# Segmented state-space scan block with routed experts and gated mixing

A Trainium2 kernel in raw Bass, and a series of changes to it. Each change is traced through the code, then its result is given.

The first block loads and transforms the weights and prepares normalised tokens, routing weights `wd` and scan inputs. In the second block the Vector engine runs `ROUNDS` rounds of an `L`-step scan over 16 segments of each sequence in parallel, with the Tensor engine forming each step's product. Meanwhile, in a loop over `NB` tiles, the Tensor engine computes two expert layers, the Scalar engine applies `gelus` and `scale`, and Pool sums the experts into `acc` and forms `diff` and `base`. Counting semaphores, several raised in advance so that the first tile does not block, order the engines, and a `fallback` repeats the scan if the rounds do not agree. A last block multiplies the scan output by `factor`, adds `X` and stores the rows.

## The inputs

The reference program's inputs, by name, type and shape:

~~~text
L0_attn_x: float32 [8, 512, 128]
L0_attn_A: float32 [64, 64]
L0_attn_dt_A: float32 []
L0_attn_B_w: float32 [64, 128]
L0_attn_B_b: float32 [64]
L0_attn_C_w: float32 [64, 128]
L0_attn_C_b: float32 [64]
L0_attn_D_w: float32 [128, 64]
L0_attn_D_b: float32 [128]
L0_attn_conv_w: float32 [128, 1, 3]
L0_attn_conv_b: float32 [128]
L0_attn_gate_w: float32 [256, 128]
L0_attn_gate_b: float32 [256]
L0_attn_ln_in_g: float32 [128]
L0_attn_ln_in_b: float32 [128]
L0_attn_ln_st_g: float32 [64]
L0_attn_ln_st_b: float32 [64]
L0_ffn_ln_gamma: float32 [128]
L0_ffn_ln_beta: float32 [128]
L0_ffn_abel_w: float32 [128, 128]
L0_ffn_abel_b: float32 [128]
L0_ffn_moe_gate_w: float32 [128, 8]
L0_ffn_moe_gate_b: float32 [8]
L0_ffn_ew1: float32 [8, 128, 256]
L0_ffn_eb1: float32 [8, 256]
L0_ffn_ew2: float32 [8, 256, 128]
L0_ffn_eb2: float32 [8, 128]
L0_ffn_gens: float32 [3, 128, 128]
L0_ffn_gc_w: float32 [256, 1]
L0_ffn_gc_b: float32 [1]
~~~

## The kernel

This version passes the check below. Parts that the changes do not touch are left out, as marked.

~~~python
from contextlib import ExitStack
import concourse.bass as bass
from concourse import mybir
ALU = mybir.AluOpType
ACT = mybir.ActivationFunctionType
AX_X = mybir.AxisListType.X
F32 = mybir.dt.float32
BF16 = mybir.dt.bfloat16
F32R = mybir.dt.float32r
P = 128
EPS = 1e-5
SCALE_STEPS = 5
TAYLOR = 10
UNROLL = 8
SEG = 16
ROUNDS = 5
MAGIC_ROUNDS = 2
TOLERANCE = 1e-5
ROOT_TOLERANCE = 4e-3
ds = bass.ds
ROOT_SCALE = 0.375 ** 0.5
ROOT_MAGIC = float(0x5F3759DF - 3051435)
ROOT_LINEAR = -1.25 / ROOT_SCALE
ROOT_CONST = 1.875
def build(nc, I, out):
    NB, T, H = I["L0_attn_x"].shape
    S = I["L0_attn_A"].shape[0]
    E, _, F = I["L0_ffn_ew1"].shape
    NROT = I["L0_ffn_gens"].shape[0]
    K = F // P
    SUB = T // P
    NS = NB * SUB
    L = T // SEG
    assert NB * SEG == P and L % UNROLL == 0 and S == 64
    assert H == P and T % P == 0 and F % P == 0 and NROT + 1 == 4 and SUB == 4 and E == 8
    with ExitStack() as ctx:
        sems = {}
        def sem(name):
            if name not in sems:
                sems[name] = ctx.enter_context(nc.semaphore(name))
            return sems[name]
        def sb(name, shape, dt=F32):
            return ctx.enter_context(nc.sbuf_tensor(name, shape, dt))
        banks = [ctx.enter_context(nc.psum_tensor(f"bank{i}", [P, 512], F32)) for i in range(8)]
# ... lines 45 to 106 left out
        X = sb("X", [P, NS, P])
# ... lines 108 to 118 left out
        CT = xaT[:, :, 0:2 * P].rearrange("p b (m n) -> p b m n", n=P)
# ... lines 120 to 126 left out
        XE, XT, EX, ET = (ex[:, i * 512:(i + 1) * 512].rearrange("p (m n) -> p m n", m=4) for i in range(4))
# ... lines 128 to 131 left out
        def buf(i):
            return fx[:, i * 512:(i + 1) * 512].rearrange("p (s h) -> p s h", s=SUB)
# ... lines 134 to 138 left out
        N_W = 19
# ... lines 140 to 149 left out
        def per_expert(ap):
            return ap.unsqueeze(2).broadcast_to([P, NS, E])
        def split_product(pe, o, a, b, start=True, stop=True):
            pe.matmul(o, a[0], b[0], start=start, stop=False)
            pe.matmul(o, a[0], b[1], start=False, stop=False)
            return pe.matmul(o, a[1], b[0], start=False, stop=stop)
        def conv_tile(n):
            return xaT[:, n, :].rearrange("p (k n) -> p k n", k=SUB)
        with nc.Block() as front:
            @front.sync
            def _(sp):
                def load(dst, src, name="weights_loaded"):
                    sp.dma_start(dst, src).then_inc(sem(name), 16)
                def as_col(name):
                    return I[name].rearrange("(p a) -> p a", a=1)
                load(gens, I["L0_ffn_gens"].rearrange("m p n -> p m n"), "expm_loaded")
                load(A_in, I["L0_attn_A"], "expm_loaded")
                load(dt_row, I["L0_attn_dt_A"], "expm_loaded")
                load(gate_w[:, :, :], I["L0_attn_gate_w"].rearrange("(j p) h -> p j h", p=P), "matrices_loaded")
                load(BC_w[:, 0, :], I["L0_attn_B_w"], "matrices_loaded")
                load(BC_w[:, 1, :], I["L0_attn_C_w"], "matrices_loaded")
                load(D_w[:, 0, :], I["L0_attn_D_w"], "matrices_loaded")
                load(D_w[:, 1, :], I["L0_attn_D_w"], "matrices_loaded")
                load(ew2[:, :, :, :], I["L0_ffn_ew2"].rearrange("e (k p) d -> p e k d", p=P), "ew2_loaded")
                load(col["ln_in_g"], as_col("L0_attn_ln_in_g"))
                load(col["ln_in_b"], as_col("L0_attn_ln_in_b"))
                load(col["conv_b"], as_col("L0_attn_conv_b"))
                load(conv_w, I["L0_attn_conv_w"].rearrange("h a k -> h (a k)"))
                load(col["gate_b_in"], I["L0_attn_gate_b"][P:2 * P].rearrange("(p a) -> p a", a=1))
                load(col["ln_gamma"], as_col("L0_ffn_ln_gamma"))
                load(col["ln_beta"], as_col("L0_ffn_ln_beta"))
                load(col["B_b"][0:S], as_col("L0_attn_B_b"))
                for half in (slice(0, S), slice(S, P)):
                    load(col["ln_st_g"][half], as_col("L0_attn_ln_st_g"))
                    load(col["ln_st_b"][half], as_col("L0_attn_ln_st_b"))
                    load(C_b_col[half], as_col("L0_attn_C_b"))
                load(eb2[:, :], I["L0_ffn_eb2"])
                load(eb1_rows[:, :], I["L0_ffn_eb1"].rearrange("e (k p) -> (e k) p", p=P))
                load(gc_w_row, I["L0_ffn_gc_w"].rearrange("p a -> a p"))
                load(mgb_row, I["L0_ffn_moe_gate_b"].rearrange("(a p) -> a p", a=1))
                load(gc_b_row, I["L0_ffn_gc_b"].rearrange("(a p) -> a p", a=1))
                for i in range(3):
                    load(bias_in[i:i + 1, 0, :], I["L0_ffn_abel_b"].rearrange("(a p) -> a p", a=1), "biases_loaded")
                    load(bias_in[i:i + 1, 1, :], I["L0_attn_D_b"].rearrange("(a p) -> a p", a=1), "biases_loaded")
                    load(bias_in[i:i + 1, 2, :], I["L0_attn_gate_b"][0:P].rearrange("(a p) -> a p", a=1), "biases_loaded")
                load(abel_in[:, :], I["L0_ffn_abel_w"], "small_loaded")
                load(router_w[:, :], I["L0_ffn_moe_gate_w"], "small_loaded")
                load(ew1_in[:, :, :], I["L0_ffn_ew1"].rearrange("e d f -> d e f"), "ew1_loaded")
# ... lines 198 to 224 left out
                def split(high, low, value):
                    pool.tensor_copy(high, value).then_inc(sem("split_high"), 1)
                    parts.append(high)
                    pool.wait_ge(sem("split_high"), len(parts))
                    pool.tensor_tensor(low, value, high.bitcast(F32), ALU.subtract).then_inc(sem("split"), 1)
                def split_tile(n):
                    pool.wait_ge(sem("zT_used"), n + 1)
                    split(xf[:, 0, n, :], xf[:, 1, n, :], gi[:, n, :])
# ... lines 233 to 236 left out
                def bias_step(ins):
                    bias_steps.append(ins)
                    ins.then_inc(sem("bias_parts"), 1)
                    pool.wait_ge(sem("bias_parts"), len(bias_steps))
                def own(i, shape):
                    return ident[0:3, i:i + 1].unsqueeze(2).broadcast_to([3] + shape)
# ... lines 243 to 420 left out
            def _(act):
# ... lines 422 to 425 left out
                def ew2_copy(q):
                    act.wait_ge(sem("ew2_T"), q + 1)
                    act.copy(ew2T[:, 2 * q:2 * q + 2, :, :], banks[3 + q][:, :].rearrange("p (e k f) -> p e k f", e=2, k=K)).then_inc(sem("ew2T_copied"), 1)
                def affine(n):
                    act.wait_ge(sem("zT"), n + 1)
                    z = banks[7 * (n % 2)][:, :]
                    act.activation(xpad[:, n * SUB + 1:(n + 1) * SUB + 1, :], z.rearrange("p (k n) -> p k n", k=SUB), ACT.Identity,
                                   bias=col["ln_in_b"], scale=col["ln_in_g"]).then_inc(sem("affine"), 1)
                    act.activation(gi[:, n, :], z, ACT.Identity, bias=col["ln_beta"], scale=col["ln_gamma"]).then_inc(sem("zT_used"), 1)
                def conv_centre(i):
                    n = conv_order[i]
                    act.wait_ge(sem("affine"), n + 1)
                    act.activation(conv_tile(n), xpad[:, n * SUB + 1:(n + 1) * SUB + 1, :], ACT.Identity, bias=col["conv_b"], scale=conv_w1)\
                       .then_inc(sem("conv_centre"), 1)
                def gate(i):
                    act.wait_ge(sem("router"), conv_order[i] + 1)
                    act.wait_ge(sem("split"), conv_order[i] + 2)
                    act.wait_ge(sem("gate_in"), i + 1)
                    act.activation(gi[:, conv_order[i], :], banks[3 + i % 2][:, :], ACT.Tanh, scale=0.5, bias=half_gate_b).then_inc(sem("gate_read"), 1)
                def rotated_copy(q):
                    act.wait_ge(sem("ew2_rotated"), q + 1)
                    act.copy(ew2[:, 2 * q:2 * q + 2, :, :], banks[1 + q % 2][:, :].rearrange("p (e k f) -> p e k f", e=2, k=K))\
                       .then_inc(sem("ew2r_ready"), 1)
# ... lines 449 to 505 left out
                act.wait_ge(sem("margin"), 1)
                act.activation(tw, w1, ACT.Tanh, scale=0.5).then_inc(sem("margin_tanh"), 1)
                rotated_copy(3)
                act.wait_ge(sem("eb2_rotated"), 1)
# ... lines 510 to 516 left out
            def _(dve):
                steps = {"norm_step": 0, "matrix_step": 0, "routing_step": 0}
                def step(ins, name):
                    steps[name] += 1
                    ins.then_inc(sem(name), 1)
                    dve.wait_ge(sem(name), steps[name])
# ... lines 523 to 554 left out
                def gated(i):
                    n = conv_order[i]
                    dve.wait_ge(sem("gate_read"), i + 1)
                    dve.scalar_tensor_tensor(out=gi[:, n, :], in0=gi[:, n, :], scalar=1.0, in1=xaT[:, n, :], op0=ALU.add, op1=ALU.mult).then_inc(sem("gated"), 1)
                def B_copy(i):
                    g = group_order[i]
                    dve.wait_ge(sem("B_proj"), i + 1)
                    dve.tensor_tensor(Dv[:, g * 8:g * 8 + 8, :], banks[5 * (1 - i % 2)][:, :].rearrange("p (k n) -> p k n", n=S),
                                      bias_all[:, 2, :].unsqueeze(1).broadcast_to([P, 8, S]), ALU.add).then_inc(sem("B_copied"), 1)
                def norm_statistics(part):
                    if part == 0:
                        dve.wait_ge(sem("stats"), NB)
# ... lines 567 to 634 left out
                step(dve.tensor_scalar(row_mean[0:S], row_mean[0:S], 1.0 / S, None, ALU.mult), "matrix_step")
                dve.tensor_scalar(AbC[:, :], EX[0:S, 3, 0:S], row_mean[0:S], None, ALU.subtract).then_inc(sem("scan_matrix"), 1)
                dve.wait_ge(sem("rot23"), 1)
                dve.tensor_copy(R23[:, :], banks[1][:, 0:P]).then_inc(sem("rot23_copied"), 1)
# ... lines 639 to 645 left out
                step(dve.tensor_scalar(row_mean_b, row_mean_b, 1.0 / S, None, ALU.mult), "matrix_step")
                dve.tensor_scalar(B_wT[:, :], B_wT[:, :], row_mean_b, 0.5, ALU.subtract, ALU.mult).then_inc(sem("B_centred"), 1)
                gated(0)
                conv(3, 4)
# ... lines 650 to 676 left out
                largest(wd[:, :, :], m2, r_2, oh2[:, :, :])
                dve.tensor_tensor(w1, m1, m2, ALU.subtract).then_inc(sem("margin"), 1)
                B_copy(2)
                B_copy(3)
# ... lines 681 to 684 left out
                step(dve.tensor_tensor(oh2[:, :, :], oh2[:, :, :], per_expert(w2), ALU.mult), "routing_step")
                dve.tensor_tensor(wd[:, :, :], oh1, oh2[:, :, :], ALU.add).then_inc(sem("weights"), 1)
                dve.wait_ge(sem("B_copied"), 4)
                dve.wait_ge(sem("first_bias"), 1)
                dve.tensor_tensor(Dv[:, 0, :], Dv[:, 0, :], bias_all[:, 1, :], ALU.subtract)
        STEPS = ROUNDS * L
        TILE_STEPS = STEPS // NB
        HALVES = 4 * E
# ... lines 693 to 713 left out
        HALF = UNROLL // 2
        PER = L + 1
        BASE = ROUNDS * PER
        psY, psS, psF = banks[0][:, 0:S], banks[0][:, S:3 * S], banks[0][0:1, 3 * S:3 * S + P]
        psN, psN2, psK = banks[0][:, S:2 * S], banks[0][:, 2 * S:3 * S], banks[0][:, 5 * S:6 * S]
        I32 = mybir.dt.int32
        def state(r, k):
            return Wst[:, k, :] if r == ROUNDS - 1 else ring[:, k % UNROLL, :]
        def cubic(dve, out, z, y, name, count):
            dve.scalar_tensor_tensor(out=w_now, in0=z, scalar=ROOT_LINEAR, in1=z, op0=ALU.add, op1=ALU.mult).then_inc(sem("root_w"), 1)
            dve.wait_ge(sem("root_w"), count)
            dve.scalar_tensor_tensor(out=out, in0=w_now, scalar=ROOT_CONST, in1=y, op0=ALU.add, op1=ALU.mult).then_inc(sem(name), 1)
        def square(dve, q, prev):
            return dve.tensor_tensor_reduce(sqj[:, :], prev, prev, ROOT_SCALE / S, ROOT_SCALE * EPS, ALU.mult, ALU.add, q)
        def first_guess(dve, count):
            dve.tensor_scalar(y_now.bitcast(I32), q_now.bitcast(I32), -0.5, ROOT_MAGIC, ALU.mult, ALU.add).then_inc(sem("root_y"), 1)
            dve.wait_ge(sem("root_y"), count)
            dve.scalar_tensor_tensor(out=z_now, in0=y_now, scalar=y_now, in1=q_now, op0=ALU.mult, op1=ALU.mult).then_inc(sem("root_z"), 1)
            dve.wait_ge(sem("root_z"), count)
        def root(dve, r, k, prev):
            turn = r * L + k
            rho = Rho[:, k:k + 1]
            if r < MAGIC_ROUNDS:
                square(dve, q_now, prev).then_inc(sem("norm"), 1)
                dve.wait_ge(sem("norm"), turn)
                first_guess(dve, turn)
# ... lines 740 to 746 left out
        def vector_step(dve, r, k):
            turn = r * PER + k + 1
            prev = state(r, k - 1) if k else start_now
            dve.wait_ge(sem("state"), turn)
            dve.transpose(wT[:, :], prev).then_inc(sem("state_T"), 1)
            if k == 0:
                if r == ROUNDS - 1:
                    dve.wait_ge(sem("expert_bias"), 2 * NB // 2)
                dve.wait_ge(sem("product"), turn)
                dve.tensor_tensor(state(r, 0), psY, Dv[:, 0, :], ALU.add).then_inc(sem("state"), 1)
                return
            root(dve, r, k, prev)
            dve.wait_ge(sem("root"), r * L + k)
            dve.wait_ge(sem("product"), turn)
            dve.scalar_tensor_tensor(out=state(r, k), in0=psY, scalar=Rho[:, k:k + 1], in1=Dv[:, k, :],
                                     op0=ALU.mult, op1=ALU.add).then_inc(sem("state"), 1)
        def vector_boundary(dve, r):
            turn = (r + 1) * PER
            last = state(r, L - 1)
            dve.wait_ge(sem("state"), turn)
            root(dve, r, L, last)
            dve.wait_ge(sem("root"), (r + 1) * L)
            dve.tensor_scalar(ends[:, :], last, Rho[:, L:L + 1], None, ALU.mult).then_inc(sem("state_T"), 1)
            if MAGIC_ROUNDS - 1 <= r < ROUNDS - 1:
                dve.scalar_tensor_tensor(out=guess_scale[:, 1:], in0=Rho[:, 1:], scalar=ROOT_SCALE / S, in1=Rho[:, 1:], op0=ALU.mult, op1=ALU.mult)
                dve.scalar_tensor_tensor(out=guess_eps[:, 1:], in0=Rho[:, 1:], scalar=ROOT_SCALE * EPS, in1=Rho[:, 1:], op0=ALU.mult, op1=ALU.mult)\
                   .then_inc(sem("guess"), 1)
            dve.wait_ge(sem("product"), turn)
            if r < 2:
                dve.tensor_copy(kept_old if r == 0 else secant_y, psN2)
                if r == 1:
                    dve.tensor_copy(new_old, psN)
                dve.tensor_copy(start_now, psN).then_inc(sem("state"), 1)
            elif r < ROUNDS - 1:
                dve.wait_ge(sem("secant"), 7 * (r - 2) + 5)
                dve.tensor_tensor_reduce(sqk[:, :], secant_x, psN2, x_inverse, x_offset, ALU.mult, ALU.add, x_factor).then_inc(sem("secant"), 1)
                dve.tensor_tensor(secant_y, psN, new_old, ALU.subtract).then_inc(sem("secant"), 1)
                dve.wait_ge(sem("secant"), 7 * (r - 2) + 7)
                if r == 2:
                    dve.tensor_copy(new_old, psN)
                dve.wait_ge(sem("secant"), 7 * (r - 2) + 6)
                dve.scalar_tensor_tensor(out=start_now, in0=secant_y, scalar=x_factor, in1=psN, op0=ALU.mult, op1=ALU.add).then_inc(sem("state"), 1)
            else:
                dve.tensor_tensor(gaps[:, 0:S], psN, start_now, ALU.subtract).then_inc(sem("gap"), 1)
            if MAGIC_ROUNDS - 1 <= r < ROUNDS - 1:
                dve.wait_ge(sem("guess"), r - MAGIC_ROUNDS + 2)
        def secant_part(dve, r, k):
            if r not in (2, 3):
                return
            if k == 1 and r == 3:
                dve.tensor_copy(secant_y, psK).then_inc(sem("kept"), 1)
            elif k == 2:
                if r == 3:
                    dve.wait_ge(sem("kept"), 1)
                dve.tensor_tensor(secant_x, secant_y, kept_old, ALU.subtract).then_inc(sem("secant"), 1)
            elif k == 3:
                dve.wait_ge(sem("secant"), 7 * (r - 2) + 1)
                dve.tensor_tensor_reduce(sqk[:, :], secant_x, secant_x, 1.0, 1e-30, ALU.mult, ALU.add, x_square).then_inc(sem("secant"), 1)
            elif k == 4:
                dve.wait_ge(sem("secant"), 7 * (r - 2) + 2)
                dve.reciprocal(x_inverse, x_square).then_inc(sem("secant"), 1)
            elif k == 5:
                dve.tensor_tensor_reduce(sqk[:, :], secant_x, secant_y, 1.0, 0.0, ALU.mult, ALU.add, x_dot).then_inc(sem("secant"), 1)
            elif k == 6:
                dve.wait_ge(sem("secant"), 7 * (r - 2) + 4)
                dve.wait_ge(sem("secant"), 7 * (r - 2) + 3)
                dve.scalar_tensor_tensor(out=x_offset, in0=x_dot, scalar=-1.0, in1=x_inverse, op0=ALU.mult, op1=ALU.mult).then_inc(sem("secant"), 1)
            elif k == 7 and r == 2:
                dve.tensor_copy(kept_old, secant_y).then_inc(sem("kept_moved"), 1)
        def vector_check(dve):
            dve.tensor_scalar(gaps[:, S:S + L], z_all[:, 1:L + 1], TOLERANCE / ROOT_TOLERANCE / ROOT_SCALE, -TOLERANCE / ROOT_TOLERANCE, ALU.mult, ALU.add)\
               .then_inc(sem("gap"), 1)
            dve.memset(ends[:, :], 0.0).then_inc(sem("cleared"), 1)
            dve.wait_ge(sem("gap"), 2)
            dve.tensor_scalar(below[:, :], gaps[:, :], TOLERANCE, None, ALU.is_le).then_inc(sem("check"), 1)
            dve.wait_ge(sem("check"), 1)
            dve.scalar_tensor_tensor(out=gaps[:, :], in0=gaps[:, :], scalar=-TOLERANCE, in1=below[:, :], op0=ALU.is_ge, op1=ALU.mult).then_inc(sem("check"), 1)
            dve.wait_ge(sem("check"), 2)
            dve.tensor_reduce(close[:, 0:1], gaps[:, :], AX_X, ALU.min).then_inc(sem("close_col"), 1)
            dve.wait_ge(sem("close_row"), 1)
            dve.tensor_reduce(close1[:, 0:1], psF, AX_X, ALU.min).then_inc(sem("check"), 1)
            dve.wait_ge(sem("check"), 3)
            dve.tensor_copy(agreed[:, :], close1[:, 0:1]).then_inc(sem("agreed"), 1)
# ... lines 830 to 837 left out
        def tensor_boundary(pe, turn):
            pe.wait_ge(sem("state_T"), turn)
            pe.matmul(psN, shift[:, :], ends[:, :], start=True, stop=True)
            pe.matmul(psN2, shift2[:, :], ends[:, :], start=True, stop=True).then_inc(sem("product"), 1)
        def vector_round(dve, r):
            def step(turn, count, prev, u, d):
                dve.wait_ge(sem("state"), turn)
                dve.transpose(wT[:, :], prev).then_inc(sem("state_T"), 1)
                exact_root(count, prev, rs[:, u:u + 1])
                dve.wait_ge(sem("product"), turn)
                dve.scalar_tensor_tensor(out=ring[:, u, :], in0=psY, scalar=rs[:, u:u + 1], in1=d, op0=ALU.mult, op1=ALU.add)\
                   .then_inc(sem("state"), 1)
            def exact_root(count, prev, out):
                square(dve, q_now, prev).then_inc(sem("exact"), 1)
                dve.wait_ge(sem("exact"), 8 * count - 7)
                dve.tensor_scalar(y_now.bitcast(I32), q_now.bitcast(I32), -0.5, ROOT_MAGIC, ALU.mult, ALU.add).then_inc(sem("exact"), 1)
                dve.wait_ge(sem("exact"), 8 * count - 6)
                dve.scalar_tensor_tensor(out=z_now, in0=y_now, scalar=y_now, in1=q_now, op0=ALU.mult, op1=ALU.mult).then_inc(sem("exact"), 1)
                dve.wait_ge(sem("exact"), 8 * count - 5)
                dve.scalar_tensor_tensor(out=w_now, in0=z_now, scalar=ROOT_LINEAR, in1=z_now, op0=ALU.add, op1=ALU.mult).then_inc(sem("exact"), 1)
                dve.wait_ge(sem("exact"), 8 * count - 4)
                dve.scalar_tensor_tensor(out=x_dot, in0=w_now, scalar=ROOT_CONST, in1=y_now, op0=ALU.add, op1=ALU.mult).then_inc(sem("exact"), 1)
                dve.wait_ge(sem("exact"), 8 * count - 3)
                dve.scalar_tensor_tensor(out=z_now, in0=x_dot, scalar=x_dot, in1=q_now, op0=ALU.mult, op1=ALU.mult).then_inc(sem("exact"), 1)
                dve.wait_ge(sem("exact"), 8 * count - 2)
                dve.scalar_tensor_tensor(out=w_now, in0=z_now, scalar=ROOT_LINEAR, in1=z_now, op0=ALU.add, op1=ALU.mult).then_inc(sem("exact"), 1)
                dve.wait_ge(sem("exact"), 8 * count - 1)
                dve.scalar_tensor_tensor(out=out, in0=w_now, scalar=ROOT_CONST, in1=x_dot, op0=ALU.add, op1=ALU.mult).then_inc(sem("exact"), 1)
                dve.wait_ge(sem("exact"), 8 * count - 0)
            at = BASE + r * PER
            dve.wait_ge(sem("cleared"), 1)
            dve.wait_ge(sem("state"), at)
            dve.tensor_copy(ring[:, UNROLL - 1, :], ends[:, :]).then_inc(sem("state"), 1)
            dve.wait_ge(sem("state"), at + 1)
            dve.transpose(wT[:, :], ring[:, UNROLL - 1, :]).then_inc(sem("state_T"), 1)
            dve.memset(rs[:, 0:1], 1.0)
            dve.wait_ge(sem("stored"), r * (2 * L // HALF) + 2)
            dve.wait_ge(sem("product"), at + 1)
            dve.tensor_tensor(ring[:, 0, :], psY, Dv[:, 0, :], ALU.add).then_inc(sem("state"), 1)
            for k in range(1, UNROLL):
                if k == HALF:
                    dve.wait_ge(sem("stored"), r * (2 * L // HALF) + 4)
                step(at + k + 1, r * L + k, ring[:, k - 1, :], k, Dv[:, k, :])
            with dve.Fori(1, L // UNROLL) as j:
                for u in range(UNROLL):
                    if u % HALF == 0:
                        dve.wait_ge(sem("stored"), r * (2 * L // HALF) + j * 4 + 2 * (u // HALF) + 2)
                    dve.wait_ge(sem("state"), at + j * UNROLL + u + 1)
                    dve.tensor_copy(ends[:, :], Dv[:, ds(j * UNROLL + u, 1), :].squeeze(1)).then_inc(sem("d_copied"), 1)
                    dve.wait_ge(sem("d_copied"), r * (L - UNROLL) + (j - 1) * UNROLL + u + 1)
                    step(at + j * UNROLL + u + 1, r * L + j * UNROLL + u, ring[:, (u - 1) % UNROLL, :], u, ends[:, :])
            last = ring[:, UNROLL - 1, :]
            dve.wait_ge(sem("state"), at + PER)
            exact_root((r + 1) * L, last, Rho[:, L:L + 1])
            dve.tensor_scalar(ends[:, :], last, Rho[:, L:L + 1], None, ALU.mult).then_inc(sem("state_T"), 1)
            dve.wait_ge(sem("product"), at + PER)
            dve.wait_ge(sem("stored"), (r + 1) * (2 * L // HALF) + 2)
            dve.tensor_copy(ends[:, :], psN).then_inc(sem("new_start"), 1)
            dve.wait_ge(sem("new_start"), r + 1)
        def tensor_round(pe, r):
            with pe.Fori(0, L // UNROLL) as j:
                for u in range(UNROLL):
                    tensor_step(pe, BASE + r * PER + j * UNROLL + u + 1)
            tensor_boundary(pe, BASE + r * PER + PER)
        def pool_round(pool, r):
            with pool.Fori(0, L // UNROLL) as j:
                for h in range(2):
                    at = j * UNROLL + h * HALF
                    part = slice(h * HALF, (h + 1) * HALF)
                    pool.wait_ge(sem("state"), BASE + r * PER + j * UNROLL + (h + 1) * HALF + 1)
                    pool.tensor_copy(Wst[:, ds(at, HALF), :], ring[:, part, :]).then_inc(sem("stored"), 1)
                    pool.tensor_copy(Rho[:, ds(at, HALF)], rs[:, part]).then_inc(sem("stored"), 1)
        def fallback(eng, one_round):
            eng.wait_ge(sem("agreed"), 1)
            settled = eng.value_load(agreed[0:1, 0:1], min_val=0, max_val=1)
            with eng.If(settled < 1):
                with eng.Fori(0, SEG) as r:
                    one_round(eng, r)
            eng.end_ifs()
# ... lines 917 to 923 left out
        def vector_dot(dve, x, w, o, s, name):
            dve.tensor_tensor_reduce(junk[:, s % 2, :], x[:, s, :], w, 1.0, 0.0, ALU.mult, ALU.add, o[:, s:s + 1]).then_inc(sem(name), 1)
        def vector_mix(dve, n, s):
            if s == 0:
                dve.wait_ge(sem("difference"), n + 1)
            if s in (2, 3):
                dve.wait_ge(sem("dot_moe"), n * SUB + s - 1)
            if s < SUB:
                vector_dot(dve, diff, gc_w_all[:, P:2 * P], dot_d, s, "dot_moe")
            else:
                dve.wait_ge(sem("dot_moe"), (n + 1) * SUB)
                dve.wait_ge(sem("dot_abel"), (n + 1) * SUB)
                dve.tensor_tensor(gc, dot_a, dot_d, ALU.add).then_inc(sem("mix_dot"), 1)
        def scalar_mix(act, n, part):
            if part == 0:
                act.wait_ge(sem("mix_dot"), n + 1)
                act.activation(gg, gc, ACT.Tanh, scale=0.5, bias=half_gc_b).then_inc(sem("mix_tanh"), 1)
                act.wait_ge(sem("mix_tanh"), n + 1)
                act.activation(gg, gg, ACT.Copy, scale=0.5, bias=0.5).then_inc(sem("mix_gate"), 1)
                act.wait_ge(sem("mix_gate"), n + 1)
                for s in range(SUB):
                    t = act.activation(pulled[:, s, :], diff[:, s, :], ACT.Copy, scale=gg[:, s:s + 1])
                t.then_inc(sem("pulled"), 1)
            else:
                act.wait_ge(sem("ffn"), n + 1)
                act.activation(silu_t, base, ACT.Tanh, scale=0.5).then_inc(sem("silu_tanh"), 1)
        def pool_mix(pool, n, part):
            if part == 0:
                pool.wait_ge(sem("pulled"), n + 1)
                pool.wait_ge(sem("base"), n + 1)
                pool.tensor_tensor(base, base, pulled[:, :, :], ALU.add).then_inc(sem("ffn"), 1)
        def vector_factor(dve, n):
            dve.wait_ge(sem("silu_tanh"), n + 1)
            dve.scalar_tensor_tensor(out=base, in0=silu_t, scalar=1.0, in1=base, op0=ALU.add, op1=ALU.mult).then_inc(sem("silu"), 1)
            dve.wait_ge(sem("silu"), n + 1)
            dve.wait_ge(sem("gate"), n + 1)
            dve.scalar_tensor_tensor(out=factor[:, n * SUB:(n + 1) * SUB, :], in0=gate_t, scalar=1.0, in1=base, op0=ALU.add, op1=ALU.mult)\
               .then_inc(sem("mixed"), 1)
        with nc.Block() as block:
            @block.tensor
            def _(pe):
                def layer1(n, e, k):
                    if k == 0:
                        pe.wait_ge(sem("hidden"), n * E + e + 1)
                    x_tile = [xf[:, a, n, :] for a in range(2)]
                    t = split_product(pe, bH[(e % 2) * 2 + k][:, :], [w[:, e, k * P:(k + 1) * P] for w in ew1], x_tile)
                    if k == K - 1:
                        t.then_inc(sem("pre_hidden"), 1)
                def layer2(n, e, h):
                    if h == 0:
                        pe.wait_ge(sem("hidden"), n * E + e + 3)
                        pe.wait_ge(sem("scaled"), n * E + e + 1)
                    for s in range(h * SUB // 2, (h + 1) * SUB // 2):
                        for k in range(K):
                            t = pe.matmul(bE[e % 2][:, s * P:(s + 1) * P], hT[:, e % 2, k, s * P:(s + 1) * P], ew2[:, e, k, :],
                                          start=(k == 0), stop=(k == K - 1))
                    if h == 1:
                        t.then_inc(sem("expert_out"), 1)
                def experts_bias(n, subtiles):
                    if subtiles[0] == 0:
                        pe.wait_ge(sem("CT_copied"), n + 1)
# ... lines 985 to 1000 left out
                def C_proj(n):
                    pe.wait_ge(sem("gate"), n + 2)
                    pe.matmul(bR[:, :], C_wT[:, :, :].rearrange("p a n -> p (a n)"), xaT[:, n, :], start=True, stop=True).then_inc(sem("C_proj"), 1)
                def expert_half(n, h):
# ... lines 1005 to 1028 left out
                        if i == 19:
                            C_proj(n)
                    tensor_boundary(pe, (r + 1) * PER)
                pe.wait_ge(sem("close_col"), 1)
                pe.transpose(psF, close[:, 0:1], ident[:, :]).then_inc(sem("close_row"), 1)
                fallback(pe, tensor_round)
            @block.scalar
            def _(act):
                act.sem_inc(sem("hidden"), 2)
                act.sem_inc(sem("scaled"), 2)
                act.sem_inc(sem("gate"), 1)
                act.sem_inc(sem("CT_copied"), 1)
                act.activation(junk_col[:, :], eps_col[:, :], ACT.Gelu)
                with act.Fori(0, NB) as n:
                    def gelus(e):
                        act.wait_ge(sem("pre_hidden"), n * E + e + 1)
                        if e >= 2:
                            act.wait_ge(sem("expert_out"), n * E + e - 1)
                        else:
                            act.wait_ge(sem("expert_out_seen"), n * E + e + 1)
                        for k in range(K):
                            t = act.activation(hT[:, e % 2, k, :], bH[(e % 2) * 2 + k][:, :], ACT.Gelu, bias=eb1_col[:, e, k:k + 1])
                        t.then_inc(sem("hidden"), 1)
                    def scale(e):
                        act.wait_ge(sem("expert_out"), n * E + e + 1)
                        act.wait_ge(sem("added"), n * E + e + 1)
                        for s in range(SUB):
                            w = wd[:, ds(n * SUB + s, 1), e:e + 1].squeeze(1)
                            t = act.activation(scaled[e % 2][:, s, :], bE[e % 2][:, s * P:(s + 1) * P], ACT.Copy, scale=w)
                        t.then_inc(sem("scaled"), 1)
                        act.sem_inc(sem("expert_out_seen"), 1)
                    gelus(0)
                    gelus(1)
                    scale(0)
                    act.wait_ge(sem("expert_bias"), 2 * (n + 1))
                    act.wait_ge(sem("difference"), n + 1)
                    act.copy(acc, bR4).then_inc(sem("sum_started"), 1)
                    gelus(2)
                    scale(1)
                    gelus(3)
                    scale(2)
                    gelus(4)
                    scalar_mix(act, n, 0)
                    act.wait_ge(sem("abel_pre"), 2 * (n + 1))
                    act.wait_ge(sem("dot_abel"), (n + 1) * SUB)
                    act.wait_ge(sem("base"), n + 1)
                    act.activation(abel, bR4, ACT.Gelu).then_inc(sem("abel"), 1)
                    scale(3)
                    gelus(5)
                    scale(4)
                    scalar_mix(act, n, 1)
                    gelus(6)
                    scale(5)
                    gelus(7)
                    scale(6)
                    act.wait_ge(sem("mixed"), n + 1)
                    for s in range(SUB):
                        q = n * SUB + s
                        t = act.activation(base[:, s, :], X[:, ds(q, 1), :].squeeze(1), ACT.Identity, scale=r1[:, ds(q, 1)], bias=nm1[:, ds(q, 1)])
                    t.then_inc(sem("residual"), 1)
                    act.wait_ge(sem("gate_pre"), n + 1)
                    act.activation(gate_t, bR4, ACT.Tanh, scale=0.5).then_inc(sem("gate"), 1)
                    act.wait_ge(sem("C_proj"), n + 1)
                    for a in range(2):
                        half = slice(a * S, (a + 1) * S)
                        t = act.activation(CT[half, ds(n, 1), :, :].squeeze(1), bR[half, :].rearrange("p (m a h) -> p m a h", m=2, a=2)[:, :, a, :],
                                           ACT.Identity, bias=C_b_col[half])
                    t.then_inc(sem("CT_copied"), 1)
                    scale(7)
                scalar_mix(act, NB, 0)
                scalar_mix(act, NB, 1)
            @block.vector
            def _(dve):
                dve.sem_inc(sem("dot_abel"), SUB)
                dve.tensor_tensor(gc_w_sum, gc_w_all[:, 0:P], gc_w_all[:, P:2 * P], ALU.add).then_inc(sem("gc_sum"), 1)
                dve.wait_ge(sem("gc_sum"), 1)
                dve.memset(start_now[:, :], 0.0).then_inc(sem("state"), 1)
                for r in range(ROUNDS):
                    for k in range(L):
                        vector_step(dve, r, k)
                        n, i = divmod(r * L + k, TILE_STEPS)
                        if 3 <= i <= 3 + SUB:
                            vector_mix(dve, n, i - 3)
                        if 12 <= i < 12 + SUB:
                            dve.wait_ge(sem("abel"), n + 1)
                            vector_dot(dve, abel, gc_w_sum, dot_a, i - 12, "dot_abel")
                        if i == 17:
                            vector_factor(dve, n)
                        secant_part(dve, r, k)
                    vector_boundary(dve, r)
                for part in range(5):
                    vector_mix(dve, NB, part)
                vector_factor(dve, NB)
                vector_check(dve)
                fallback(dve, vector_round)
            @block.gpsimd
            def _(pool):
                pool.sem_inc(sem("stored"), 2)
                pool.sem_inc(sem("added"), 2)
                pool.sem_inc(sem("expert_out_seen"), 2)
                pool.sem_inc(sem("difference"), 1)
                pool.sem_inc(sem("base"), 1)
                with pool.Fori(0, NB) as n:
                    def add(e):
                        pool.wait_ge(sem("scaled"), n * E + e + 3)
                        if e == 0:
                            pool.wait_ge(sem("sum_started"), n + 1)
                        else:
                            pool.wait_ge(sem("added"), n * E + e + 2)
                        pool.tensor_tensor(acc, acc, scaled[e % 2], ALU.add).then_inc(sem("added"), 1)
                    add(0)
                    add(1)
                    add(2)
                    pool_mix(pool, n, 0)
                    add(3)
                    add(4)
                    add(5)
                    add(6)
                    add(7)
                    pool.wait_ge(sem("added"), n * E + E + 2)
                    pool.wait_ge(sem("abel"), n + 1)
                    pool.wait_ge(sem("pulled"), n + 1)
                    pool.wait_ge(sem("mix_dot"), n + 1)
                    pool.tensor_tensor(diff, acc, abel, ALU.subtract).then_inc(sem("difference"), 1)
                    pool.wait_ge(sem("residual"), n + 1)
                    pool.tensor_tensor(base, base, abel, ALU.add).then_inc(sem("base"), 1)
                pool_mix(pool, NB, 0)
                fallback(pool, pool_round)
        outb = gi.rearrange("p b (s h) -> p b s h", s=SUB)
        with nc.Block() as block:
            @block.vector
            def _(dve):
                H2 = L // 4
                for g in range(4):
                    part = slice(g * H2, (g + 1) * H2)
                    r = Rho[:, g * H2 + 1:(g + 1) * H2 + 1]
                    dve.tensor_tensor(Wst[:, part, :], Wst[:, part, :], r.unsqueeze(2).broadcast_to([P, H2, S]), ALU.mult).then_inc(sem("normalised"), 1)
                for g in range(4):
                    part = slice(g * 4, (g + 1) * 4)
                    dve.wait_ge(sem("state_affine"), g + 1)
                    cs = csT[:, part, :].rearrange("p (b m) n -> p b m n", m=2)
                    dve.tensor_tensor(cs, cs, CT[:, 2 * g:2 * g + 2], ALU.mult).then_inc(sem("csT"), 1)
                for n in range(NB):
                    dve.wait_ge(sem("ssm"), n + 1)
                    dve.scalar_tensor_tensor(out=outb[:, n], in0=banks[4 + n % 4][:, :].rearrange("p (s h) -> p s h", s=SUB), scalar=0.25,
                                             in1=factor[:, (n + 1) * SUB:(n + 2) * SUB, :], op0=ALU.mult, op1=ALU.mult).then_inc(sem("gated_ssm"), 1)
                    if n % 2:
                        dve.wait_ge(sem("gated_ssm"), n + 1)
                        dve.tensor_tensor(outb[:, n], outb[:, n], X[:, n * SUB:(n + 1) * SUB, :], ALU.add).then_inc(sem("odd_rows"), 1)
            @block.gpsimd
            def _(pool):
                for n in range(0, NB, 2):
                    pool.wait_ge(sem("gated_ssm"), n + 1)
                    pool.tensor_tensor(outb[:, n], outb[:, n], X[:, n * SUB:(n + 1) * SUB, :], ALU.add).then_inc(sem("even_rows"), 1)
            @block.tensor
            def _(pe):
                for g in range(4):
                    pe.wait_ge(sem("normalised"), g + 1)
                    for q in range(4 * g, 4 * g + 4):
                        t = pe.transpose(banks[g][:, (q % 4) * P:(q % 4 + 1) * P], Wst[:, 2 * q:2 * q + 2, :].rearrange("p k n -> p (k n)"), ident[:, :])
                    t.then_inc(sem("cs_T"), 1)
                for n in range(NB):
                    pe.wait_ge(sem("csT"), n // 2 + 1)
                    if n >= 4:
                        pe.wait_ge(sem("gated_ssm"), n - 3)
                    pe.matmul(banks[4 + n % 4][:, :], ones3[:, :], D_b3, start=True, stop=False)
                    for s in range(SUB):
                        t = pe.matmul(banks[4 + n % 4][:, s * P:(s + 1) * P], csT[:, 2 * n + s // 2, :], D_wT[:, s % 2, :],
                                      start=False, stop=(s == SUB - 1))
                    t.then_inc(sem("ssm"), 1)
            @block.scalar
            def _(act):
                for g in range(4):
                    act.wait_ge(sem("cs_T"), g + 1)
                    act.activation(csT[:, g * 4:g * 4 + 4, :], banks[g][:, :].rearrange("p (k n) -> p k n", k=4), ACT.Identity,
                                   scale=col["ln_st_g"], bias=col["ln_st_b"]).then_inc(sem("state_affine"), 1)
            @block.sync
            def _(sp):
                rows_out = out.rearrange("b (q k) h -> (b q) k h", k=L)
                for n in range(NB):
                    sp.wait_ge(sem("odd_rows" if n % 2 else "even_rows"), n // 2 + 1)
                    sp.dma_start(rows_out[:, n * SUB:(n + 1) * SUB, :], outb[:, n]).then_inc(sem("out_stored"), 16)
                sp.wait_ge(sem("out_stored"), 16 * NB)
_INS = ["L0_attn_x", "L0_attn_A", "L0_attn_dt_A", "L0_attn_B_w", "L0_attn_B_b", "L0_attn_C_w", "L0_attn_C_b", "L0_attn_D_w",
# ... lines 1213 to 1216 left out
def kernel(**inputs):
# ... lines 1218 to 1223 left out
    for name in _INS:
# ... lines 1225 to 1228 left out
        I[name] = nc.dram_tensor(f"in_{name}", a.shape, _mybir.dt.from_np(a.dtype), kind="ExternalInput").ap()
    out = nc.dram_tensor("out_0", inputs["L0_attn_x"].shape, _mybir.dt.float32, kind="ExternalOutput").ap()
# ... lines 1231 to 1234 left out
~~~

## The check

Each version is built for the chip and then run in the instruction-level simulator with its race detector on. The run must end, and the outputs must be finite and agree with the reference within bounds. A version can fail by a data race (a PSUM bank conflict among them), a semaphore race, a deadlock, NaN or inf, wrong values, a read of memory that it has not written, or a refusal by the build. The simulator fills memory that was never written with NaN and refuses most reads of bytes that still belong to an earlier tile.

## Change 1, to the kernel above

~~~diff
--- before.py
+++ after.py
@@ -972,7 +972,7 @@
                 def layer2(n, e, h):
                     if h == 0:
                         pe.wait_ge(sem("hidden"), n * E + e + 3)
-                        pe.wait_ge(sem("scaled"), n * E + e + 1)
+                        pe.wait_ge(sem("added"), n * E + e + 1)
                     for s in range(h * SUB // 2, (h + 1) * SUB // 2):
                         for k in range(K):
                             t = pe.matmul(bE[e % 2][:, s * P:(s + 1) * P], hT[:, e % 2, k, s * P:(s + 1) * P], ew2[:, e, k, :],
~~~

In layer2 the Tensor engine's wait before writing bE[e % 2] moves from the semaphore scaled to the semaphore added, with the same threshold n * E + e + 1. Two things are to be checked: whether add(e - 2) can always finish without anything that layer2(e) must first produce, and whether added at that count implies that scale(e - 2) has finished reading bE[e % 2].

`pool.sem_inc(sem("added"), 2)` starts the count and each add contributes one, so `added` stands at n * E + e + 1 once add(e - 2) is complete; e = 0 and 1 of tile 0 need 1 and 2, which the start value covers. By the time of this wait, layer2(e) has already waited for `hidden` at n * E + e + 3, which is gelus(e). On the Scalar engine scale(e - 2) stands before gelus(e) for every e, with scale(6) and scale(7) of the previous tile before gelus(0) and gelus(1). `sum_started` stands before gelus(2), `pulled` before gelus(5), and `abel` and `residual` before the next gelus(0). `mix_dot` was awaited in scalar_mix. All that add(e - 2) and the Pool lines ahead of it need therefore lies before layer2(e).

add(e - 2) itself waits for `scaled` at n * E + (e - 2) + 3, which is n * E + e + 1. scale increments `scaled` on the last of its four activations that read `bE[e % 2]`. `added` at the threshold thus follows the old condition, and the bank is free.

Verdict: it passes the check.

Result: the version passed the check.

## Change 2, to the kernel above

~~~diff
--- before.py
+++ after.py
@@ -952,13 +952,19 @@
                 pool.wait_ge(sem("pulled"), n + 1)
                 pool.wait_ge(sem("base"), n + 1)
                 pool.tensor_tensor(base, base, pulled[:, :, :], ALU.add).then_inc(sem("ffn"), 1)
-        def vector_factor(dve, n):
-            dve.wait_ge(sem("silu_tanh"), n + 1)
-            dve.scalar_tensor_tensor(out=base, in0=silu_t, scalar=1.0, in1=base, op0=ALU.add, op1=ALU.mult).then_inc(sem("silu"), 1)
-            dve.wait_ge(sem("silu"), n + 1)
-            dve.wait_ge(sem("gate"), n + 1)
-            dve.scalar_tensor_tensor(out=factor[:, n * SUB:(n + 1) * SUB, :], in0=gate_t, scalar=1.0, in1=base, op0=ALU.add, op1=ALU.mult)\
-               .then_inc(sem("mixed"), 1)
+            elif part == 1:
+                pool.wait_ge(sem("silu_tanh"), n + 1)
+                pool.tensor_tensor(silu_t, silu_t, base, ALU.mult).then_inc(sem("silu_product"), 1)
+            elif part == 2:
+                pool.wait_ge(sem("silu_product"), n + 1)
+                pool.tensor_tensor(base, silu_t, base, ALU.add).then_inc(sem("silu"), 1)
+            elif part == 3:
+                pool.wait_ge(sem("silu"), n + 1)
+                pool.wait_ge(sem("gate"), n + 1)
+                pool.tensor_tensor(gate_t, gate_t, base, ALU.mult).then_inc(sem("gate_product"), 1)
+            else:
+                pool.wait_ge(sem("gate_product"), n + 1)
+                pool.tensor_tensor(factor[:, ds(n * SUB, SUB), :], gate_t, base, ALU.add).then_inc(sem("mixed"), 1)
         with nc.Block() as block:
             @block.tensor
             def _(pe):
@@ -1112,13 +1118,10 @@
                         if 12 <= i < 12 + SUB:
                             dve.wait_ge(sem("abel"), n + 1)
                             vector_dot(dve, abel, gc_w_sum, dot_a, i - 12, "dot_abel")
-                        if i == 17:
-                            vector_factor(dve, n)
                         secant_part(dve, r, k)
                     vector_boundary(dve, r)
                 for part in range(5):
                     vector_mix(dve, NB, part)
-                vector_factor(dve, NB)
                 vector_check(dve)
                 fallback(dve, vector_round)
             @block.gpsimd
@@ -1142,7 +1145,11 @@
                     pool_mix(pool, n, 0)
                     add(3)
                     add(4)
+                    pool_mix(pool, n, 1)
+                    pool_mix(pool, n, 2)
                     add(5)
+                    pool_mix(pool, n, 3)
+                    pool_mix(pool, n, 4)
                     add(6)
                     add(7)
                     pool.wait_ge(sem("added"), n * E + E + 2)
@@ -1152,7 +1159,8 @@
                     pool.tensor_tensor(diff, acc, abel, ALU.subtract).then_inc(sem("difference"), 1)
                     pool.wait_ge(sem("residual"), n + 1)
                     pool.tensor_tensor(base, base, abel, ALU.add).then_inc(sem("base"), 1)
-                pool_mix(pool, NB, 0)
+                for part in range(5):
+                    pool_mix(pool, NB, part)
                 fallback(pool, pool_round)
         outb = gi.rearrange("p b (s h) -> p b s h", s=SUB)
         with nc.Block() as block:
~~~

The vector_factor work moves from the Vector engine to pool_mix on GPSIMD, as four tensor_tensor parts that update silu_t and gate_t in place. Two things are to be checked: whether parts 1 to 4, where they stand between the add calls, wait on nothing that needs a later Pool instruction, and whether every access to silu_t, gate_t and base is ordered against the Scalar engine's accesses.

Part 1 stands behind add(4) and waits for `silu_tanh`, which scalar_mix(act, n, 1) raises after `ffn` from part 0. Ahead of it on the Scalar engine, scale(4) needs `added` at n * E + 5, which is add(2), and layer2(4) needs scale(2). `gate` at n + 1 is the start value or the previous tile's Tanh, issued before scalar_mix(act, n, 1). The other waits name the preceding part. The first Scalar wait that needs add(5) is the one for `mixed`, through part 4; add(5) needs `scaled` at n * E + 8, which is scale(5), and that stands before it. None of the parts needs a later Pool instruction.

`silu_t` is written before `silu_tanh` and touched by parts 1 and 2 afterwards. `gate_t` is touched by parts 3 and 4 after `gate`. The Scalar read of `base` ends with `silu_tanh`, before part 2 writes. Part 4 raises `mixed`, and `act.wait_ge(sem("mixed"), n + 1)` precedes the next Scalar writes of `base`, `gate_t` and `silu_t`.

For NB = 8 the waits need 9: `silu_tanh` comes from scalar_mix(act, NB, 1), and `gate` is 1 + 8. Product plus `base` equals the old (t + 1) * `base`.

Verdict: it passes the check.

Result: the version passed the check.

## Change 3, to the kernel above

~~~diff
--- before.py
+++ after.py
@@ -1112,7 +1112,7 @@
                         if 12 <= i < 12 + SUB:
                             dve.wait_ge(sem("abel"), n + 1)
                             vector_dot(dve, abel, gc_w_sum, dot_a, i - 12, "dot_abel")
-                        if i == 17:
+                        if i == 17 and n:
                             vector_factor(dve, n)
                         secant_part(dve, r, k)
                     vector_boundary(dve, r)
~~~

The call of vector_factor at i == 17 is now made only for nonzero n, so tile 0 skips it. Two things are to be checked: whether mixed still reaches n + 1 for the Scalar engine's wait in every tile, and whether silu still reaches the n + 1 that vector_factor itself waits for in the calls that remain.

NB is 8, L is 32 and `TILE_STEPS` is 20. `mixed` has no start value here; vector_factor raises it once per call. In tile 0 the Scalar engine stands at `act.wait_ge(sem("mixed"), n + 1)`, which needs 1. With n = 0 skipped, the first call is vector_factor(dve, 1), at step 37 of the scan.

To get from step 17 to step 37 the Vector engine needs `product` for each step. The Tensor program holds C_proj(0) at `if i == 19:`, with `pe.wait_ge(sem("gate"), n + 2)`, so 2. `gate` is 1 from `act.sem_inc(sem("gate"), 1)`, and the Tanh that adds the second increment stands behind the `mixed` wait. Matmuls start in program order (the Trainium skill, "PSUM — Partial Sum Buffer"), so later products do not come. Tensor waits for Scalar, Scalar for Vector, Vector for Tensor.

`silu` is the second fault: the call for n = 1 would raise it to 1 and then wait for 2. That line lies behind the circle, which closes first.

Verdict: it deadlocks.

Result: the version deadlocked.

~~~text
DeadlockException: Deadlock detected!
simulate(): machine quiescent with 17 timeline(s) still parked — deadlock:
  Core 0: PE waits for ACT, ACT waits for DVE, DVE waits for PE.
  The program has branches, so an instruction said to be still to come may never run.
  Core 0: PE is stuck at I-1384 (Matmult, kernel.py:1003): gate (Sem194) is 1 and must be >= 2. ACT I-4473 (Ac
~~~

## Change 4, on top of change 2

~~~diff
--- before.py
+++ after.py
@@ -1159,8 +1159,7 @@
                     pool.tensor_tensor(diff, acc, abel, ALU.subtract).then_inc(sem("difference"), 1)
                     pool.wait_ge(sem("residual"), n + 1)
                     pool.tensor_tensor(base, base, abel, ALU.add).then_inc(sem("base"), 1)
-                for part in range(5):
-                    pool_mix(pool, NB, part)
+                pool_mix(pool, NB, 0)
                 fallback(pool, pool_round)
         outb = gi.rearrange("p b (s h) -> p b s h", s=SUB)
         with nc.Block() as block:
~~~

After the tile loop the Pool program now calls pool_mix for NB with part 0 only, in place of all five parts. Two things are to be checked: whether factor[:, NB * SUB:(NB + 1) * SUB, :] is written before the last block reads it, and whether no remaining wait on silu, gate_product or mixed needs an increment from the dropped parts.

In the version it starts from, part 4 writes `factor[:, ds(n * SUB, SUB), :]`. The loop runs n = 0 to 7 and so fills slots 0 to 31. Slots 32 to 35 belong to n = NB = 8, and the call kept for NB is part 0, which only adds `pulled` into `base`. In the last block the Vector engine multiplies tile n by `factor[:, (n + 1) * SUB:(n + 2) * SUB, :]`; for n = 7 that is slots 32 to 35. The gated feed-forward product of the last tile is never stored there, so the multiplication takes whatever bytes that memory held.

`mixed` is awaited by the Scalar engine up to n + 1 = 8, and the loop raises it eight times. `silu` and `gate_product` are awaited only in parts 3 and 4, which in the loop follow the parts that raise them. scalar_mix(act, NB, 1) needs `ffn` at 9, which part 0 for NB still gives. Nothing stalls.

The program therefore runs to its end and stores `outb[:, 7]`, which is rows 28 to 31 of every 32-row segment, built from a wrong factor.

Verdict: it gives wrong values.

Result: the version gave wrong values.

~~~text
output 0 (8, 512, 128): relative error 3.597e-01 (under 2e-2 is asked for); farthest at (4, 220, 93): 0.9039592742919922 for 158.85662841796875
~~~

## Change 5, on top of change 2

~~~diff
--- before.py
+++ after.py
@@ -954,17 +954,14 @@
                 pool.tensor_tensor(base, base, pulled[:, :, :], ALU.add).then_inc(sem("ffn"), 1)
             elif part == 1:
                 pool.wait_ge(sem("silu_tanh"), n + 1)
-                pool.tensor_tensor(silu_t, silu_t, base, ALU.mult).then_inc(sem("silu_product"), 1)
+                pool.scalar_tensor_tensor(out=base, in0=silu_t, scalar=1.0, in1=base, op0=ALU.add, op1=ALU.mult).then_inc(sem("silu"), 1)
             elif part == 2:
-                pool.wait_ge(sem("silu_product"), n + 1)
-                pool.tensor_tensor(base, silu_t, base, ALU.add).then_inc(sem("silu"), 1)
+                pass
             elif part == 3:
                 pool.wait_ge(sem("silu"), n + 1)
                 pool.wait_ge(sem("gate"), n + 1)
-                pool.tensor_tensor(gate_t, gate_t, base, ALU.mult).then_inc(sem("gate_product"), 1)
-            else:
-                pool.wait_ge(sem("gate_product"), n + 1)
-                pool.tensor_tensor(factor[:, ds(n * SUB, SUB), :], gate_t, base, ALU.add).then_inc(sem("mixed"), 1)
+                pool.scalar_tensor_tensor(out=factor[:, n * SUB:(n + 1) * SUB, :], in0=gate_t, scalar=1.0, in1=base, op0=ALU.add, op1=ALU.mult)\
+                    .then_inc(sem("mixed"), 1)
         with nc.Block() as block:
             @block.tensor
             def _(pe):
@@ -978,7 +975,7 @@
                 def layer2(n, e, h):
                     if h == 0:
                         pe.wait_ge(sem("hidden"), n * E + e + 3)
-                        pe.wait_ge(sem("scaled"), n * E + e + 1)
+                        pe.wait_ge(sem("added"), n * E + e + 1)
                     for s in range(h * SUB // 2, (h + 1) * SUB // 2):
                         for k in range(K):
                             t = pe.matmul(bE[e % 2][:, s * P:(s + 1) * P], hT[:, e % 2, k, s * P:(s + 1) * P], ew2[:, e, k, :],
@@ -1041,7 +1038,6 @@
             @block.scalar
             def _(act):
                 act.sem_inc(sem("hidden"), 2)
-                act.sem_inc(sem("scaled"), 2)
                 act.sem_inc(sem("gate"), 1)
                 act.sem_inc(sem("CT_copied"), 1)
                 act.activation(junk_col[:, :], eps_col[:, :], ACT.Gelu)
@@ -1055,38 +1051,23 @@
                         for k in range(K):
                             t = act.activation(hT[:, e % 2, k, :], bH[(e % 2) * 2 + k][:, :], ACT.Gelu, bias=eb1_col[:, e, k:k + 1])
                         t.then_inc(sem("hidden"), 1)
-                    def scale(e):
-                        act.wait_ge(sem("expert_out"), n * E + e + 1)
-                        act.wait_ge(sem("added"), n * E + e + 1)
-                        for s in range(SUB):
-                            w = wd[:, ds(n * SUB + s, 1), e:e + 1].squeeze(1)
-                            t = act.activation(scaled[e % 2][:, s, :], bE[e % 2][:, s * P:(s + 1) * P], ACT.Copy, scale=w)
-                        t.then_inc(sem("scaled"), 1)
-                        act.sem_inc(sem("expert_out_seen"), 1)
                     gelus(0)
                     gelus(1)
-                    scale(0)
                     act.wait_ge(sem("expert_bias"), 2 * (n + 1))
                     act.wait_ge(sem("difference"), n + 1)
                     act.copy(acc, bR4).then_inc(sem("sum_started"), 1)
                     gelus(2)
-                    scale(1)
                     gelus(3)
-                    scale(2)
                     gelus(4)
                     scalar_mix(act, n, 0)
                     act.wait_ge(sem("abel_pre"), 2 * (n + 1))
                     act.wait_ge(sem("dot_abel"), (n + 1) * SUB)
                     act.wait_ge(sem("base"), n + 1)
                     act.activation(abel, bR4, ACT.Gelu).then_inc(sem("abel"), 1)
-                    scale(3)
                     gelus(5)
-                    scale(4)
                     scalar_mix(act, n, 1)
                     gelus(6)
-                    scale(5)
                     gelus(7)
-                    scale(6)
                     act.wait_ge(sem("mixed"), n + 1)
                     for s in range(SUB):
                         q = n * SUB + s
@@ -1100,7 +1081,6 @@
                         t = act.activation(CT[half, ds(n, 1), :, :].squeeze(1), bR[half, :].rearrange("p (m a h) -> p m a h", m=2, a=2)[:, :, a, :],
                                            ACT.Identity, bias=C_b_col[half])
                     t.then_inc(sem("CT_copied"), 1)
-                    scale(7)
                 scalar_mix(act, NB, 0)
                 scalar_mix(act, NB, 1)
             @block.vector
@@ -1131,9 +1111,10 @@
                 pool.sem_inc(sem("expert_out_seen"), 2)
                 pool.sem_inc(sem("difference"), 1)
                 pool.sem_inc(sem("base"), 1)
-                with pool.Fori(0, NB) as n:
+                for n in range(NB):
                     def add(e):
-                        pool.wait_ge(sem("scaled"), n * E + e + 3)
+                        pool.wait_ge(sem("expert_out"), n * E + e + 1)
+                        pool.sem_inc(sem("expert_out_seen"), 1)
                         if e == 0:
                             pool.wait_ge(sem("sum_started"), n + 1)
                         else:
@@ -1145,11 +1126,7 @@
                     pool_mix(pool, n, 0)
                     add(3)
                     add(4)
-                    pool_mix(pool, n, 1)
-                    pool_mix(pool, n, 2)
                     add(5)
-                    pool_mix(pool, n, 3)
-                    pool_mix(pool, n, 4)
                     add(6)
                     add(7)
                     pool.wait_ge(sem("added"), n * E + E + 2)
@@ -1159,8 +1136,7 @@
                     pool.tensor_tensor(diff, acc, abel, ALU.subtract).then_inc(sem("difference"), 1)
                     pool.wait_ge(sem("residual"), n + 1)
                     pool.tensor_tensor(base, base, abel, ALU.add).then_inc(sem("base"), 1)
-                for part in range(5):
-                    pool_mix(pool, NB, part)
+                pool_mix(pool, NB, 0)
                 fallback(pool, pool_round)
         outb = gi.rearrange("p b (s h) -> p b s h", s=SUB)
         with nc.Block() as block:
~~~

The Scalar engine's scale function goes, add waits on expert_out, pool_mix uses scalar_tensor_tensor with only part 0 called, layer2 waits on added, and the Pool loop is unrolled. Two things are to be checked: whether mixed reaches n + 1 for the Scalar engine's wait in each tile, and whether scaled[e % 2] holds the weighted expert output when add reads it.

The increment of `mixed` now stands in part 3 of pool_mix, and the Pool program calls pool_mix with part 0 alone, in each tile and for NB. vector_factor is already gone in the version it starts from. In tile 0 the Scalar engine does get as far as the wait: gelus(7) needs `expert_out` at 6, so layer2(5), which needs `added` at 6, so add(3), which stands behind pool_mix(pool, 0, 0), and that has its `pulled` and `base`. Then comes `act.wait_ge(sem("mixed"), n + 1)` with `mixed` at 0.

Behind that wait stand `residual` and the Tanh that would raise `gate` from 1 to 2. Pool needs `residual` at 1 to end its tile. C_proj(0) on the Tensor engine needs `gate` at 2, and the Vector engine needs the products that follow C_proj. Every engine stops behind the Scalar engine.

`scaled[e % 2]` was written with the `wd` weights by the removed scale, yet add still adds it into `acc`. That is a second fault, of values; the stall in tile 0 comes before any output is stored.

Verdict: it deadlocks.

Result: the version deadlocked.

~~~text
DeadlockException: Deadlock detected!
simulate(): machine quiescent with 18 timeline(s) still parked — deadlock:
  The program has branches, so an instruction said to be still to come may never run.
  Core 0: ACT is stuck at I-
~~~

## Change 6, to the kernel above

~~~diff
--- before.py
+++ after.py
@@ -1118,7 +1118,6 @@
                     vector_boundary(dve, r)
                 for part in range(5):
                     vector_mix(dve, NB, part)
-                vector_factor(dve, NB)
                 vector_check(dve)
                 fallback(dve, vector_round)
             @block.gpsimd
@@ -1128,9 +1127,10 @@
                 pool.sem_inc(sem("expert_out_seen"), 2)
                 pool.sem_inc(sem("difference"), 1)
                 pool.sem_inc(sem("base"), 1)
-                with pool.Fori(0, NB) as n:
+                for n in range(NB):
                     def add(e):
-                        pool.wait_ge(sem("scaled"), n * E + e + 3)
+                        pool.wait_ge(sem("expert_out"), n * E + e + 1)
+                        pool.sem_inc(sem("expert_out_seen"), 1)
                         if e == 0:
                             pool.wait_ge(sem("sum_started"), n + 1)
                         else:
~~~

The final vector_factor call for NB goes, the Pool tile loop becomes a Python loop, and add waits on expert_out instead of scaled and increments expert_out_seen. Two things are to be checked: whether add's read of scaled[e % 2] is ordered after the write in scale(e), and whether factor[:, NB * SUB:(NB + 1) * SUB, :] is written before the last block reads it.

scale(e) on the Scalar engine writes `scaled[e % 2]` after `expert_out` at n * E + e + 1 and `added` at the same number. add(e) on Pool now waits for that same `expert_out` count in place of `scaled`. For e = 0 one order remains: add(0) also waits for `sum_started`, raised by `act.copy(acc, bR4)`, which stands behind scale(0). For e = 1 in tile 0, add(1) waits for `expert_out` at 2 and `added` at 3, its own predecessor. scale(1) waits for `expert_out` at 2 and `added` at 2, which the start value already gives, and it stands behind gelus(2). Neither waits for the other, so Pool can read `scaled[1]` while or before the Scalar engine writes it. The read and the write of that buffer are unordered, and on a chip `acc` could take stale bytes.

`factor[:, 32:36, :]` was written by the dropped call for NB = 8, and the last block reads it for n = 7. That is a second fault; the race lies in tile 0 and is met long before the last block.

Verdict: it fails with a data race.

Result: the version failed with a data race.

~~~text
RaceCondition: Single-core race (core 0)
WRITE(xpad) without proper synchronization with prior op READ(xpad) which is Pool instruction #75, but this WRITE is only synchronized with Pool instructions through #73.
Prior Instruction I-7504 :  PL TensorTensor wait:S[added]>=3 out=[dt.float32@xpad_set+1536:[[4352, 128], [1, 512]]] in=[dt.float32@xpad_set+1536:[[4352, 128], [1, 512]], dt.float32@xpad_set+3584:[[4352, 128], [1, 512]]] op=AluOpType.add  update:S[added]++1
Current Instruction I-4170 : ACT Activation out=[dt.float32@xpad_set+3584:[[4352, 128], [1, 128]]] in=[dt.float32@bank6_set:[[512, 128], [1, 128]], 0, dt.float32@wd_set:R[Activation_tmp_4168][[256, 128], [1, 1]], 0] func=ActivationFunctionType.Copy 
~~~
